# A change to a kernel

A Trainium2 kernel in raw Bass. Each change is traced through the code before it is run; then its result is given, and at the end why.

## The inputs

From the reference program:

~~~python
kernel_name = 'mk_flamingo_gated_d2_seqx_r8_421dc9'
~~~

The reference program's inputs, by name, type and shape:

~~~text
x: float32 [4, 256, 256]
ctx_1024: float32 [4, 256, 128]
mask_BxS2_bf1: bool [4, 256]
g_xattn: float32 [2]
g_ffn: float32 [2]
L0_xattn_in_proj_w: float32 [256, 128]
L0_xattn_conv_w: float32 [256, 1, 4]
L0_xattn_conv_b: float32 [256]
L0_xattn_x_proj_w: float32 [40, 256]
L0_xattn_dt_proj_w: float32 [256, 8]
L0_xattn_dt_proj_b: float32 [256]
L0_xattn_A_log: float32 [256, 16]
L0_xattn_D: float32 [256]
L0_ffn_gate_w: float32 [64, 256]
L0_ffn_wg: float32 [64, 256, 96]
L0_ffn_wu: float32 [64, 256, 96]
L0_ffn_wd: float32 [64, 96, 256]
L1_xattn_Wq: float32 [256, 2048]
L1_xattn_Wk: float32 [128, 1024]
L1_xattn_Wv: float32 [128, 1024]
L1_xattn_Wo: float32 [2048, 256]
L1_ffn_w1: float32 [1024, 256]
L1_ffn_b1: float32 [1024]
L1_ffn_ln_g: float32 [1024]
L1_ffn_ln_b: float32 [1024]
L1_ffn_w2: float32 [256, 1024]
L1_ffn_b2: float32 [256]
~~~

## The kernel

This version passes the check below. Parts that the changes do not touch are left out, as marked.

~~~python
from contextlib import ExitStack
import concourse.bass as bass
from concourse import mybir
ALU = mybir.AluOpType
ACT = mybir.ActivationFunctionType
AX = mybir.AxisListType
F32 = mybir.dt.float32
F32R = mybir.dt.float32r
BF16 = mybir.dt.bfloat16
I32 = mybir.dt.int32
U32 = mybir.dt.uint32
U8 = mybir.dt.uint8
P = 128
class Chain:
    def __init__(self, engine, sem):
        self.engine, self.sem, self.base, self.n = engine, sem, 0, 0
    def step(self, ins):
        self.n += 1
        ins.then_inc(self.sem, 1)
    def wait(self, back=0):
        self.engine.wait_ge(self.sem, self.base + self.n - back)
    def link(self, ins):
        self.step(ins)
        self.wait()
B, L, H, DM = 4, 256, 256, 128
NT = B * L // P
NS, NCONV, DTR = 16, 4, 8
DT = H // P
E, K, CAP, I = 64, 8, 64, 96
SLOTS = E * CAP
NH, NKV, DH = 16, 8, 128
FI = 1024
FT = FI // P
EPS = 1e-5
MAGIC = 12582912.0
GROUP = 4
RING = 4
NG = E // GROUP
NPAIR = E // 2
PAD = NCONV - 1
MASKED = -1e30
def build_program(nc, t, out):
    with ExitStack() as ctx:
        mamba_scope = ExitStack()
        def sb(name, shape, dt=F32, scope=ctx):
            return scope.enter_context(nc.sbuf_tensor(name, shape, dt))
        def sem(name):
            return ctx.enter_context(nc.semaphore(name))
        ps = ctx.enter_context(nc.psum_tensor("ps", [P, 8, 512], F32))
        xin = nc.dram_tensor("expert_in", (SLOTS, H), F32, kind="Internal").ap()
        eout = nc.dram_tensor("expert_out", (SLOTS + 1, H), F32, kind="Internal").ap()
        ident = sb("ident", [P, P])
        identb = sb("identb", [P, P], BF16)
        ones = sb("ones", [P, P])
        onesb = sb("onesb", [P, P], BF16)
        before = sb("before", [P, P], BF16)
        mhalf = sb("mhalf", [P, 8])
        x = sb("x", [P, NT, H])
        xn = sb("xn", [P, NT, H])
# ... lines 60 to 62 left out
        tg = sb("tg", [P, 4])
        stats = sb("stats", [P, NT, 6])
        mv = sb("mv", [P, NT, 2])
# ... lines 66 to 75 left out
        def msb(name, shape, dt=F32):
            return sb(name, shape, dt, mamba_scope)
# ... lines 78 to 129 left out
        w1T = sb("w1T", [P, 2, FI], BF16)
        w2T = sb("w2T", [P, FT, H], BF16)
        wmean = sb("wmean", [P, 2])
# ... lines 133 to 141 left out
        def psb(name, shape, dt=F32):
            return sb(name, shape, dt, prep_scope)
# ... lines 144 to 153 left out
        G = sb("G", [P, 2, K, H])
        xb = ebuf[:, 0:2 * H].rearrange("p (a h) -> p a h", a=2)
# ... lines 156 to 173 left out
        flat_a = wgu[:].rearrange("p a b c d -> p (a b c d)")
        flat_b = wdn[:].rearrange("p a b c -> p (a b c)")
        hbuf = flat_a[:, 0:2 * FI].rearrange("p (a n) -> p a n", a=2)
        sqbuf = flat_a[:, 2 * FI:3 * FI]
        lng, lnb, b1v = (flat_a[:, k * FI:(k + 1) * FI] for k in (3, 4, 5))
        b2v = flat_b[:, 0:H]
        xq = flat_b[:, H:2 * H].bitcast(BF16)[:, 0:H]
        xqT = flat_b[:, 2 * H:3 * H].bitcast(BF16)[:, 0:H]
        hq = flat_b[:, 3 * H:5 * H].bitcast(BF16)
        hqT = flat_b[:, 5 * H:7 * H].bitcast(BF16)
        yb = flat_b[:, 7 * H:9 * H].rearrange("p (a n) -> p a n", a=2)
        fs = sb("fs", [P, 16])
        d_ctx, d_win, d_small, d_x = sem("d_ctx"), sem("d_win"), sem("d_small"), sem("d_x")
        d_zero, d_attn, d_ffn = sem("d_zero"), sem("d_attn"), sem("d_ffn")
        d_w = [sem(f"d_w{k}") for k in range(RING)]
# ... lines 189 to 205 left out
        logits_ready, lsub_ready, pexp_ready = sem("logits_ready"), sem("lsub_ready"), sem("pexp_ready")
        chosen_ready, pos_ready, idx_ready = sem("chosen_ready"), sem("pos_ready"), sem("idx_ready")
        dve_steps, act_steps, pool_steps = sem("dve_steps"), sem("act_steps"), sem("pool_steps")
        d_out = [sem("d_out0"), sem("d_out1")]
        d_vec = sem("d_vec")
        d_xe = [sem(f"d_xe{k}") for k in range(4)]
        d_eo = [sem(f"d_eo{k}") for k in range(2)]
# ... lines 213 to 228 left out
        pT_in_psum, pT_hi, pT_ready = sem("pT_in_psum"), sem("pT_hi"), sem("pT_ready")
        av_done, o_hi, o_ready, o_added = sem("av_done"), sem("o_hi"), sem("o_ready"), sem("o_added")
        x3_ready = sem("x3_ready")
        f_ve, f_root, f_xn, f_sq = sem("f_ve"), sem("f_root"), sem("f_xn"), sem("f_sq")
        f_q, f_qT, f_qTr, f_h, f_hs, f_act = (sem("f_q"), sem("f_qT"), sem("f_qTr"), sem("f_h"), sem("f_hs"),
                                              sem("f_act"))
        f_hn, f_sq2, f_hq, f_hqT, f_hqTr, f_y, f_out = (sem("f_hn"), sem("f_sq2"), sem("f_hq"), sem("f_hqT"),
                                                        sem("f_hqTr"), sem("f_y"), sem("f_out"))
        mb_ready = sem("mb_ready")
        f_hs1, f_steps = sem("f_hs1"), sem("f_steps")
        comb_steps, ln_steps, inv_steps = sem("comb_steps"), sem("ln_steps"), sem("inv_steps")
        block = ctx.enter_context(nc.Block())
        def wait_count(engine, s, n):
            if not isinstance(n, int) or n > 0:
                engine.wait_ge(s, n)
        def bank(k):
            return ps[:, k, :]
        def cols(ap, a, b):
            return ap[:, a:b]
        @block.sync
        def _(sp_):
            dma = sp_.dma_start
            dma(ctx_tm[:], t["ctx_1024"].rearrange("b (c p) d -> p (b c) d", p=P)).then_inc(d_ctx, 16)
            with nc.allow_non_contiguous_dma(reason="a few hundred values"):
                dma(win[:], t["L0_xattn_in_proj_w"].rearrange("(t p) d -> p t d", p=P)).then_inc(d_win, 16)
                dma(convw[:], t["L0_xattn_conv_w"].rearrange("(t p) a k -> p t (a k)", p=P)).then_inc(d_win, 16)
                dma(xpw[:], t["L0_xattn_x_proj_w"]).then_inc(d_small, 16)
                dma(dtw[:], t["L0_xattn_dt_proj_w"].rearrange("(t p) r -> p t r", p=P)).then_inc(d_small, 16)
                dma(gw_nat[:], t["L0_ffn_gate_w"]).then_inc(d_small, 16)
                dma(convb[:], t["L0_xattn_conv_b"].rearrange("(t p) -> p t", p=P)).then_inc(d_small, 16)
                dma(dtb[:], t["L0_xattn_dt_proj_b"].rearrange("(t p) -> p t", p=P)).then_inc(d_small, 16)
                dma(dskip[:], t["L0_xattn_D"].rearrange("(t p) -> p t", p=P)).then_inc(d_small, 16)
                dma(alog[:], t["L0_xattn_A_log"].rearrange("(t p) n -> p t n", p=P)).then_inc(d_small, 16)
                dma(gates[:, 0:2], t["g_xattn"].partition_broadcast(P)).then_inc(d_small, 16)
                dma(gates[:, 2:4], t["g_ffn"].partition_broadcast(P)).then_inc(d_small, 16)
            dma(x[:], t["x"].rearrange("b (c p) h -> p (b c) h", p=P)).then_inc(d_x, 16)
            dma(mk8[:].rearrange("p b l -> p (b l)"),
                t["mask"].rearrange("b l -> (b l)").partition_broadcast(P)).then_inc(d_small, 16)
            sp_.wait_ge(zeros_ready, 1)
            for k in range(4):
                dma(xin[1024 * k:1024 * (k + 1)].rearrange("(p r) h -> p (r h)", p=P), zeros[:]).then_inc(d_zero, 16)
            dma(eout[SLOTS:SLOTS + 1], zeros[0:1, 0:H]).then_inc(d_zero, 16)
            def weights(group, slot, wait):
                if wait is not None:
                    sp_.wait_ge(down_done, wait)
                es = slice(group * GROUP, group * GROUP + GROUP) if isinstance(group, int) else \
                    bass.ds(group * GROUP, GROUP)
                for k, name in enumerate(("L0_ffn_wg", "L0_ffn_wu")):
                    dma(wgu[:, slot, k], t[name][es].rearrange("e (p j) i -> p e (j i)", j=2)).then_inc(d_w[slot], 16)
                dma(wdn[0:I, slot], t["L0_ffn_wd"][es].rearrange("e i h -> i e h")).then_inc(d_w[slot], 16)
            for g in range(RING):
                weights(g, g, None)
            sp_.wait_ge(idx_ready, 2)
            dma(wk, t["L1_xattn_Wk"]).then_inc(d_attn, 16)
            dma(wvv, t["L1_xattn_Wv"]).then_inc(d_attn, 16)
            dma(wq[:], t["L1_xattn_Wq"].rearrange("(j p) n -> p j n", p=P)).then_inc(d_attn, 16)
            dma(wo[:], t["L1_xattn_Wo"].rearrange("(h p) n -> p h n", p=P)).then_inc(d_attn, 16)
            dma(w1, t["L1_ffn_w1"].rearrange("(c p) h -> p c h", p=P)).then_inc(d_ffn, 16)
            sp_.wait_ge(kvT_in_psum, 4)
            dma(w2[:], t["L1_ffn_w2"].rearrange("(c p) n -> p c n", p=P)).then_inc(d_ffn, 16)
            sp_.wait_ge(d_scat[0], 16 * 32)
            sp_.wait_ge(d_scat[1], 16 * 32)
            sp_.wait_ge(wtern_ready, 1)
            def rows(p, j, wait):
                if wait is not None:
                    sp_.wait_ge(xeT_in_psum, wait)
                at = slice(P * p, P * p + P) if isinstance(p, int) else bass.ds(P * p, P)
                dma(xe[:, j % 4], xin[at]).then_inc(d_xe[j % 4], 16)
            for p in range(4):
                rows(p, p, None)
# ... lines 299 to 306 left out
            feed(NPAIR // 8 - 1, True)
            sp_.wait_ge(down_done, NPAIR)
            for dst, name in ((b1v, "L1_ffn_b1"), (lng, "L1_ffn_ln_g"), (lnb, "L1_ffn_ln_b"), (b2v, "L1_ffn_b2")):
                dma(dst, t[name].partition_broadcast(P)).then_inc(d_vec, 16)
            out_rows = out.rearrange("b (c p) h -> (b c) p h", p=P)
            def store(c, k):
                sp_.wait_ge(f_out, c + 1)
                dst = out_rows[c] if isinstance(c, int) else \
                    out_rows[bass.ds(c, 1)].rearrange("a p h -> (a p) h")
                dma(dst, yb[:, k, :]).then_inc(d_out[k], 16)
            with sp_.Fori(0, NT // 2) as r:
                for k in range(2):
                    store(2 * r + k, k)
            for k in range(2):
                sp_.wait_ge(d_out[k], 16 * (NT // 2))
                sp_.wait_ge(d_eo[k], 16 * (NPAIR // 2))
            sp_.wait_ge(d_zero, 80)
        @block.gpsimd
        def _(pool):
            chain = Chain(pool, pool_steps)
            nc.gpsimd.memset(ident[:], 0.0).then_inc(pool_steps, 1)
            nc.gpsimd.memset(ones[:], 1.0).then_inc(pool_steps, 1)
            nc.gpsimd.memset(onesb[:], 1.0).then_inc(pool_steps, 1)
            nc.gpsimd.memset(picks[:], 0.0).then_inc(pool_steps, 1)
            chain.n = 4
            chain.wait()
            chain.link(nc.gpsimd.affine_select(out=ident[:], in_=ident[:], compare_op=ALU.not_equal, fill=1.0, base=0,
                                               pattern=[[-1, P]], channel_multiplier=1))
            nc.gpsimd.tensor_copy(identb[:], ident[:]).then_inc(consts_ready, 1)
            nc.gpsimd.affine_select(out=before[:], in_=onesb[:], compare_op=ALU.is_gt, fill=0.0, base=0,
                                    pattern=[[1, P]], channel_multiplier=-1).then_inc(consts_ready, 1)
            nc.gpsimd.memset(mhalf[:], -0.5).then_inc(consts_ready, 1)
            for part in (0, 64, 96):
                chain.link(nc.gpsimd.affine_select(out=picks[:], in_=picks[:], compare_op=ALU.not_equal, fill=1.0,
                                                   base=-part, pattern=[[-1, 32]], channel_multiplier=1))
            nc.gpsimd.tensor_copy(sel[:], picks[:].unsqueeze(2).to_broadcast([P, 32, P])).then_inc(sel_ready, 1)
            nc.gpsimd.iota(iota_e[:], [[1, E]], base=0, channel_multiplier=0,
                           allow_small_or_imprecise_dtypes=True).then_inc(consts_ready, 1)
            nc.gpsimd.iota(iota_slot[:], [[CAP, E]], base=0, channel_multiplier=0,
                           allow_small_or_imprecise_dtypes=True).then_inc(consts_ready, 1)
            pool.wait_ge(consts_ready, 3)
            pool.wait_ge(ve_ready, 1)
            nc.gpsimd.tensor_tensor(rstd[:], ve[:], mhalf[:], ALU.pow).then_inc(rstd_ready, 1)
            pool.wait_ge(d_zero, 80)
            for hb in range(2):
                pool.wait_ge(ve_ready, 2 + hb)
                nc.gpsimd.tensor_tensor(rstd[:, 4 * hb:4 * hb + 4], ve[:, 4 * hb:4 * hb + 4], mhalf[:, 0:4],
                                        ALU.pow).then_inc(rstd_ready, 1)
                pool.wait_ge(idx_ready, hb + 1)
                pool.wait_ge(xn_ready, 4 * (hb + 1))
                for c in range(4 * hb, 4 * hb + 4):
                    for k in range(K):
                        nc.gpsimd.indirect_dma_start(
                            xin, bass.IndirectOffsetOnAxis(ap=idx_s[:, c * K + k:c * K + k + 1], axis=0),
                            xn[:, c, :], None, bounds_check=SLOTS - 1, oob_is_err=False).then_inc(d_scat[hb], 16)
            def put(p, j):
                pool.wait_ge(eo_ready, p + 1)
                at = slice(P * p, P * p + P) if isinstance(p, int) else bass.ds(P * p, P)
                pool.dma_start(eout[at], eo[:, j % 2]).then_inc(d_eo[j % 2], 16)
            with pool.Fori(0, NPAIR // 2) as r:
                for j in range(2):
                    put(2 * r + j, j)
            for k in range(2):
                pool.wait_ge(d_eo[k], 16 * (NPAIR // 2))
            pool.wait_ge(mn_ready, 2 * NKV)
            pool.wait_ge(wternT_ready, 4)
            def gather(b, cc, k):
                if cc == 0 and k == 0:
                    pool.wait_ge(idx_here, b + 1)
                    nc.gpsimd.tensor_tensor(spare_pool[:], mhalf[:, 0:2], mhalf[:, 0:2], ALU.mult)
                nc.gpsimd.indirect_dma_start(
# ... lines 378 to 380 left out
            def root3(b):
                pool.wait_ge(ve3_ready, b + 1)
                nc.gpsimd.tensor_tensor(rstd3[:], ve3[:], mhalf[:, 0:2], ALU.pow)\
                    .then_inc(rstd3_ready, 1)
            def normalise(b, h):
                i = NH * b + h
                pool.wait_ge(p_inv, i + 1)
                wait_count(pool, pT_in_psum, i - 1)
                nc.gpsimd.tensor_tensor(pn[:, h % 2], pr[:, h % 2],
                                        pinv[:, h % 2, :].unsqueeze(2).to_broadcast([P, 2, L]), ALU.mult)\
                    .then_inc(p_ready, 1)
            def attend(b, first, last):
                for h in range(NH):
                    if not last and h == 13:
                        root3(b + 1)
                    if not (first and h == 0):
                        normalise(b, h - 1)
                    if not last and h < K:
                        for k in range(2):
                            gather(b + 1, h // 4, 2 * (h % 4) + k)
                if last:
                    normalise(b, NH - 1)
# ... lines 403 to 407 left out
            with pool.Fori(1, B - 1) as b:
                attend(b, False, False)
            attend(B - 1, False, True)
            with pool.Fori(0, NT) as c:
                for k, at in enumerate((0, 1, 2, 1)):
                    pool.wait_ge(f_ve, 4 * c + k + 1)
                    nc.gpsimd.tensor_tensor(fs[:, 4 + at:5 + at], fs[:, at:at + 1], mhalf[:, 0:1], ALU.pow)\
                        .then_inc(f_root, 1)
        @block.scalar
        def _(act):
            chain = Chain(act, act_steps)
            A = nc.scalar.activation
# ... lines 420 to 424 left out
            for d in range(DT):
                act.wait_ge(winT_in_psum, d + 1)
                A(winT[:, d], bank(2 + d).rearrange("p (k e) -> p k e", k=NCONV), ACT.Copy).then_inc(winT_ready, 1)
            act.wait_ge(d_small, 160)
            for d in range(DT):
# ... lines 430 to 437 left out
            last.then_inc(sz_ready, 1)
            A(tg[:], gates[:], ACT.Tanh).then_inc(tg_ready, 1)
            A(amat[:], alog[:], ACT.Exp).then_inc(a_exp, 1)
            for d in range(DT):
# ... lines 442 to 488 left out
            def turn(p, j):
                act.wait_ge(xeT_in_psum, p + 1)
                if not isinstance(p, int) or p > 1:
                    act.wait_ge(gu_done, p - 1)
                A(xeT[:, j % 2].rearrange("p a b -> p (a b)"), bank(j % 2)[:, 0:2 * P], ACT.Copy).then_inc(xeT_ready, 1)
# ... lines 494 to 510 left out
            def context_high(b):
                wait_count(act, s_done, NH * b)
                A(cT[0][:], ctxT[:, bass.ds(b, 1), PAD:].rearrange("p a l -> p (a l)"), ACT.Copy).then_inc(c_hi, 1)
            def context_rows_high(b):
                wait_count(act, av_done, NH * b)
                A(cS[0][:], ctx_tm[:, bass.ds(2 * b, 2), :], ACT.Copy).then_inc(cs_hi, 1)
            def norm_high(b):
                act.wait_ge(xnT3_in_psum, b + 1)
                A(xnT3[0][:].rearrange("p a b -> p (a b)"), bank(0), ACT.Copy).then_inc(xnT3_hi, 1)
            def keep_x2(b):
                act.wait_ge(combined, 2 * b + 2)
                A(x[:, bass.ds(2 * b, 2), :], xb, ACT.Copy).then_inc(x2_kept, 1)
            def q_high(b, h):
                i = NH * b + h
                act.wait_ge(q_done, i + 1)
                wait_count(act, s_done, i - 1)
                A(qT[0][:, h % 2], bank(0)[:, 0:L], ACT.Copy).then_inc(q_hi, 1)
            def exps(b, h):
                i = NH * b + h
# ... lines 530 to 535 left out
            def pT_high(b, h):
                i = NH * b + h
                act.wait_ge(pT_in_psum, i + 1)
                wait_count(act, av_done, i - 1)
                A(pT[0][:, h % 2].rearrange("p a b -> p (a b)"), bank(3 + h % 2), ACT.Copy).then_inc(pT_hi, 1)
            def o_high(b, h):
                i = NH * b + h
                act.wait_ge(av_done, i + 1)
                wait_count(act, o_added, i - 1)
                A(oT[0][:, h % 2], bank(5)[:, 0:L], ACT.Copy).then_inc(o_hi, 1)
            def attend(b, first, last):
                for h in range(NH + 3 if last else NH):
                    if h == NH - 2 and not last:
                        norm_high(b + 1)
                    if h == 3 and not first:
                        context_rows_high(b)
                    if not (first and h < 2) and h < NH + 2:
                        pT_high(b, h - 2)
                    if h == NH - 1 and not last:
                        context_high(b + 1)
                    if not (first and h < 3):
                        o_high(b, h - 3)
                    if not (last and h + 2 >= NH):
                        q_high(b, h + 2)
                    if h < NH:
                        exps(b, h)
                    if h == NH - 3 and not last:
                        keep_x2(b + 1)
# ... lines 564 to 570 left out
            with act.Fori(1, B - 1) as b:
                attend(b, False, False)
            attend(B - 1, False, True)
            def ffn(c, k):
                act.wait_ge(f_xn, c + 1)
                A(sqbuf[:, 0:H], xn[:, k, :], ACT.Square, accum_out=fs[:, 8:9]).then_inc(f_sq, 1)
                act.wait_ge(f_qT, c + 1)
                A(xqT, bank(0).bitcast(BF16)[:, 0:H], ACT.Copy).then_inc(f_qTr, 1)
                act.wait_ge(f_h, c + 1)
                A(hbuf[:, k, :], hbuf[:, k, :], ACT.Silu).then_inc(f_hs, 1)
                act.wait_ge(f_hs, c + 1)
                A(hbuf[:, k, :], hbuf[:, k, :], ACT.Gelu).then_inc(f_act, 1)
                act.wait_ge(f_hn, c + 1)
                A(sqbuf, hbuf[:, k, :], ACT.Square, accum_out=fs[:, 9:10]).then_inc(f_sq2, 1)
                act.wait_ge(f_hqT, c + 1)
                A(hqT, bank(3).bitcast(BF16), ACT.Copy).then_inc(f_hqTr, 1)
            with act.Fori(0, NT // 2) as r:
                for k in range(2):
                    ffn(2 * r + k, k)
        @block.tensor
        def _(pe):
            pe.wait_ge(consts_ready, 1)
# ... lines 593 to 783 left out
            def mm3(o, lhs, rhs, start, stop):
                pe.matmul(o, lhs[0], rhs[0], start=start, stop=False)
                pe.matmul(o, lhs[0], rhs[1], start=False, stop=False)
                return pe.matmul(o, lhs[1], rhs[0], start=False, stop=stop)
# ... lines 788 to 845 left out
            def attend(b, first, last):
                for h in range(NH + 4 if last else NH):
                    if h == NH - 2 and not last:
                        turn_xn3(b + 1)
                    if not (first and h < 2) and h < NH + 2:
                        turn_p(b, h - 2)
                    if h < NH:
                        scores(b, h)
                    if not (first and h < 3) and h < NH + 3:
                        values(b, h - 3)
                    if not (last and h + 2 >= NH):
                        queries(b, h + 2)
                    if not (first and h < 4):
                        project(b, h - 4)
# ... lines 860 to 863 left out
            with pe.Fori(1, B - 1) as b:
                attend(b, False, False)
            attend(B - 1, False, True)
            def ffn(c):
                pe.wait_ge(f_q, c + 1)
                for j in range(2):
                    last = pe.transpose(bank(0).bitcast(BF16)[:, P * j:P * j + P], xq[:, P * j:P * j + P], identb[:])
                last.then_inc(f_qT, 1)
                pe.wait_ge(f_qTr, c + 1)
                for n in range(2):
                    for j in range(2):
                        last = pe.matmul(bank(1 + n), xqT[:, P * j:P * j + P], w1T[:, j, 512 * n:512 * n + 512],
                                         start=(j == 0), stop=(j == 1))
                last.then_inc(f_hs1, 1)
                pe.wait_ge(f_hq, c + 1)
                for j in range(FT):
                    last = pe.transpose(bank(3).bitcast(BF16)[:, P * j:P * j + P], hq[:, P * j:P * j + P], identb[:])
                last.then_inc(f_hqT, 1)
                pe.wait_ge(f_hqTr, c + 1)
                for j in range(FT):
                    last = pe.matmul(ps[:, 4, 0:H], hqT[:, P * j:P * j + P], w2T[:, j, :],
                                     start=(j == 0), stop=(j == FT - 1))
                last.then_inc(f_y, 1)
            pe.wait_ge(x3_ready, B)
            with pe.Fori(0, NT) as c:
                ffn(c)
        @block.vector
        def _(dve):
            V = nc.vector
# ... lines 893 to 921 left out
            chain.wait()
            V.tensor_scalar(ve[:], mv[:, :, 1], EPS, None, ALU.add).then_inc(ve_ready, 1)
            dve.wait_ge(rstd_ready, 1)
            V.scalar_tensor_tensor(nmr[:], mv[:, :, 0], -1.0, rstd[:], ALU.mult, ALU.mult).then_inc(nmr_ready, 1)
            dve.wait_ge(xdbl_done, 2)
            xdbl = ps[:, 4:6, :].rearrange("p a b -> p (a b)")
# ... lines 928 to 934 left out
            dve.wait_ge(a_exp, 1)
            V.tensor_scalar(amat[:], amat[:], -1.0, None, ALU.mult).then_inc(a_ready, 1)
            for d in range(DT):
                dve.wait_ge(sp_exp, d + 1)
# ... lines 939 to 1105 left out
            def hold():
                V.memset(spare[:, 0:1], 0.0)
# ... lines 1108 to 1135 left out
            def next_indices(b):
                V.tensor_copy(idx_b[:], idx_g[:, bass.ds(2 * b * K, 2 * K)]).then_inc(idx_here, 1)
# ... lines 1138 to 1147 left out
            def low(dst, src, hi, s):
                V.tensor_tensor(dst, src, hi.bitcast(F32), ALU.subtract).then_inc(s, 1)
            def batch_mask(b):
                wait_count(dve, s_masked, NH * b)
                V.tensor_copy(mb[:], mbias[:, bass.ds(b, 1), :].rearrange("p a l -> p (a l)")).then_inc(mb_ready, 1)
            def context_low(b):
                dve.wait_ge(c_hi, b + 1)
                low(cT[1][:], ctxT[:, bass.ds(b, 1), PAD:].rearrange("p a l -> p (a l)"), cT[0][:], c_ready)
# ... lines 1156 to 1207 left out
            def attend(b, first, last):
                if not last:
                    next_indices(b + 1)
                for h in range(NH + 3 if last else NH):
                    if h == NH - 2 and not last:
                        norm_low(b + 1)
                    if h == 3 and not first:
                        context_rows_low(b)
                    if h == 4 and not first:
                        add_attention(b - 1)
                    if not (first and h < 1) and h < NH + 1:
                        inverse(b, h - 1)
                    if not (first and h < 2) and h < NH + 2:
                        pT_low(b, h - 2)
                    if h < NH:
                        masked(b, h)
                    if h == NH - 1 and not last:
                        batch_mask(b + 1)
                        context_low(b + 1)
                    if not (first and h < 3):
                        o_low(b, h - 3)
                    if not (last and h + 2 >= NH):
                        q_low(b, h + 2)
                    if 5 <= h < 13 and not last:
                        for k in range(2):
                            add_choice(b + 1, (h - 5) // 4, 2 * ((h - 5) % 4) + k)
                    if h in (9, 12) and not last:
                        add_experts(b + 1, h // 12)
                    if h == 13 and not last:
                        norm3(b + 1)
                if last:
                    add_attention(b)
# ... lines 1240 to 1257 left out
            dve.wait_ge(xnT3_in_psum, B)
            dve.wait_ge(d_vec, 64)
            chain.link(V.tensor_scalar(wmean[:], wmean[:], 1.0 / 127.0, None, ALU.mult))
            def quantise(link, src, dst, root, amax, which):
                link(V.tensor_scalar(fs[:, 12:13], amax, root, 1e-5, ALU.mult, ALU.max))
                link(V.reciprocal(fs[:, 10:11], fs[:, 12:13]))
                link(V.tensor_scalar(fs[:, 10:11], fs[:, 10:11], 127.0, None, ALU.mult))
                link(V.tensor_scalar(fs[:, 11:12], fs[:, 12:13], wmean[:, which:which + 1], None, ALU.mult))
                link(V.tensor_scalar(src, src, root, fs[:, 10:11], ALU.mult, ALU.mult))
                link(V.tensor_scalar(src, src, MAGIC, MAGIC, ALU.add, ALU.subtract))
                return V.tensor_scalar(dst, src, 127.0, -128.0, ALU.min, ALU.max)
            def ffn(c, k):
                per = 23
                n = [0]
                def link(ins):
                    n[0] += 1
                    ins.then_inc(f_steps, 1)
                    dve.wait_ge(f_steps, per * c + n[0])
                xc = x[:, bass.ds(c, 1), :].rearrange("p a h -> p (a h)")
                xf = xb[:, k, :]
                link(V.tensor_copy(xf, xc))
                link(V.bn_stats(stats[:, 0, :], xf))
                hold()
                link(V.bn_aggr(mv[:, 0, :], stats[:, 0, :]))
                V.tensor_scalar(fs[:, 0:1], mv[:, 0, 1:2], EPS, None, ALU.add).then_inc(f_ve, 1)
                dve.wait_ge(f_root, 4 * c + 1)
                V.tensor_scalar(xn[:, k, :], xf, mv[:, 0, 0:1], fs[:, 4:5], ALU.subtract, ALU.mult).then_inc(f_xn, 1)
                dve.wait_ge(f_xn, c + 1)
                link(V.tensor_reduce(fs[:, 13:14], xn[:, k, :], AX.X, ALU.max, apply_absolute_value=True))
                dve.wait_ge(f_sq, c + 1)
                V.tensor_scalar(fs[:, 1:2], fs[:, 8:9], 1.0 / H, EPS, ALU.mult, ALU.add).then_inc(f_ve, 1)
                dve.wait_ge(f_root, 4 * c + 2)
                quantise(link, xn[:, k, :], xq, fs[:, 5:6], fs[:, 13:14], 0).then_inc(f_q, 1)
                dve.wait_ge(f_hs1, c + 1)
                for j in range(2):
                    last = V.scalar_tensor_tensor(hbuf[:, k, 512 * j:512 * j + 512], bank(1 + j), fs[:, 11:12],
                                                  b1v[:, 512 * j:512 * j + 512], ALU.mult, ALU.add)
                last.then_inc(f_h, 1)
                dve.wait_ge(f_act, c + 1)
                for j in range(2):
                    link(V.bn_stats(stats[:, j, :], hbuf[:, k, 512 * j:512 * j + 512]))
                hold()
                link(V.bn_aggr(mv[:, 1, :], stats[:, 0:2, :].rearrange("p a b -> p (a b)")))
                V.tensor_scalar(fs[:, 2:3], mv[:, 1, 1:2], EPS, None, ALU.add).then_inc(f_ve, 1)
                dve.wait_ge(f_root, 4 * c + 3)
                link(V.tensor_scalar(hbuf[:, k, :], hbuf[:, k, :], mv[:, 1, 0:1], fs[:, 6:7], ALU.subtract, ALU.mult))
                link(V.tensor_tensor(hbuf[:, k, :], hbuf[:, k, :], lng, ALU.mult))
                V.tensor_tensor(hbuf[:, k, :], hbuf[:, k, :], lnb, ALU.add).then_inc(f_hn, 1)
                dve.wait_ge(f_hn, c + 1)
                link(V.tensor_reduce(fs[:, 13:14], hbuf[:, k, :], AX.X, ALU.max, apply_absolute_value=True))
                dve.wait_ge(f_sq2, c + 1)
                V.tensor_scalar(fs[:, 1:2], fs[:, 9:10], 1.0 / FI, EPS, ALU.mult, ALU.add).then_inc(f_ve, 1)
                dve.wait_ge(f_root, 4 * c + 4)
                quantise(link, hbuf[:, k, :], hq, fs[:, 5:6], fs[:, 13:14], 1).then_inc(f_hq, 1)
                dve.wait_ge(f_y, c + 1)
                if not isinstance(c, int) or c > 1:
                    dve.wait_ge(d_out[k], 8 * (c - k))
                link(V.scalar_tensor_tensor(yb[:, k, :], ps[:, 4, 0:H], fs[:, 11:12], b2v, ALU.mult, ALU.add))
                V.scalar_tensor_tensor(yb[:, k, :], yb[:, k, :], tg[:, 3:4], xf, ALU.mult, ALU.add).then_inc(f_out, 1)
                assert n[0] == per, n[0]
            for k in range(2):
                ffn(k, k)
            with dve.Fori(1, NT // 2) as r:
                for k in range(2):
                    ffn(2 * r + k, k)
def kernel(**inputs):
    import numpy as np
    import concourse.bacc as bacc
    from concourse.bass_utils import run_bass_kernel_spmd
    nc = bacc.Bacc("TRN2", target_bir_lowering=False, num_devices=1)
    arrays, tensors = {}, {}
    for name, value in inputs.items():
        a = np.ascontiguousarray(value)
        key = "mask" if name == "mask_BxS2_bf1" else name
        if key == "mask":
            a = a.view(np.uint8)
        arrays[f"in_{key}"] = a
        tensors[key] = nc.dram_tensor(f"in_{key}", a.shape, mybir.dt.from_np(a.dtype), kind="ExternalInput").ap()
    out = nc.dram_tensor("out_0", (B, L, H), F32, kind="ExternalOutput").ap()
    build_program(nc, tensors, out)
    r = run_bass_kernel_spmd(nc, [arrays], core_ids=[0])
    return r.results[0]["out_0"]
~~~

## The check

Each version is built for the chip and then run in the instruction-level simulator with its race detector on. The run must end, and the outputs must be finite and agree with the reference within bounds. A version can fail by a data race, a semaphore race, a deadlock, NaN or inf, wrong values, a read of memory that it has not written, or a refusal by the build. The simulator fills memory that was never written with NaN and refuses most reads of bytes that still belong to an earlier tile. The race detector takes semaphore waits and drains, with what follows from them, as order. Queue order serves between TensorE's matmuls and transposes, except in the row-tile case below; on another engine it does not order a compute instruction's write after an earlier compute instruction's read, whatever the distance. It also counts as data races, when nothing orders them, two engines on one PSUM bank and 32-partition quadrant, reads included; two matmuls from different row tiles of one tiling mode into one bank and quadrant; and two Pool instructions in which different Q7 cores both read or both write the same 16 partitions, the cores being counted from each operand's start partition. A wait on an engine's compute instruction covers its earlier compute instructions. Most reads of SBUF or PSUM bytes last written under another tensor's name are refused, padding included.

## Change 1, to the kernel above

~~~diff
--- before.py
+++ after.py
@@ -177,12 +177,19 @@
         sqbuf = flat_a[:, 2 * FI:3 * FI]
         lng, lnb, b1v = (flat_a[:, k * FI:(k + 1) * FI] for k in (3, 4, 5))
         b2v = flat_b[:, 0:H]
-        xq = flat_b[:, H:2 * H].bitcast(BF16)[:, 0:H]
-        xqT = flat_b[:, 2 * H:3 * H].bitcast(BF16)[:, 0:H]
-        hq = flat_b[:, 3 * H:5 * H].bitcast(BF16)
-        hqT = flat_b[:, 5 * H:7 * H].bitcast(BF16)
-        yb = flat_b[:, 7 * H:9 * H].rearrange("p (a n) -> p a n", a=2)
-        fs = sb("fs", [P, 16])
+        xq = flat_b[:, H:2 * H].bitcast(BF16)
+        xqT = flat_b[:, 2 * H:3 * H].bitcast(BF16)
+        hq = flat_b[:, 3 * H:7 * H].bitcast(BF16)
+        hqT = flat_b[:, 7 * H:11 * H].bitcast(BF16)
+        yb = flat_b[:, 11 * H:13 * H].rearrange("p (a n) -> p a n", a=2)
+        fve = sb("fve", [P, 2, 2])
+        frt = sb("frt", [P, 2, 2])
+        fms = sb("fms", [P, 2, 2])
+        frm = sb("frm", [P, 2, 2])
+        famax = sb("famax", [P, 2, 2])
+        fqs = sb("fqs", [P, 2, 2])
+        fback = sb("fback", [P, 2, 2])
+        fsq = sb("fsq", [P, 2])
         d_ctx, d_win, d_small, d_x = sem("d_ctx"), sem("d_win"), sem("d_small"), sem("d_x")
         d_zero, d_attn, d_ffn = sem("d_zero"), sem("d_attn"), sem("d_ffn")
         d_w = [sem(f"d_w{k}") for k in range(RING)]
@@ -206,7 +213,7 @@
         logits_ready, lsub_ready, pexp_ready = sem("logits_ready"), sem("lsub_ready"), sem("pexp_ready")
         chosen_ready, pos_ready, idx_ready = sem("chosen_ready"), sem("pos_ready"), sem("idx_ready")
         dve_steps, act_steps, pool_steps = sem("dve_steps"), sem("act_steps"), sem("pool_steps")
-        d_out = [sem("d_out0"), sem("d_out1")]
+        d_out = sem("d_out")
         d_vec = sem("d_vec")
         d_xe = [sem(f"d_xe{k}") for k in range(4)]
         d_eo = [sem(f"d_eo{k}") for k in range(2)]
@@ -229,13 +236,16 @@
         pT_in_psum, pT_hi, pT_ready = sem("pT_in_psum"), sem("pT_hi"), sem("pT_ready")
         av_done, o_hi, o_ready, o_added = sem("av_done"), sem("o_hi"), sem("o_ready"), sem("o_added")
         x3_ready = sem("x3_ready")
-        f_ve, f_root, f_xn, f_sq = sem("f_ve"), sem("f_root"), sem("f_xn"), sem("f_sq")
-        f_q, f_qT, f_qTr, f_h, f_hs, f_act = (sem("f_q"), sem("f_qT"), sem("f_qTr"), sem("f_h"), sem("f_hs"),
-                                              sem("f_act"))
-        f_hn, f_sq2, f_hq, f_hqT, f_hqTr, f_y, f_out = (sem("f_hn"), sem("f_sq2"), sem("f_hq"), sem("f_hqT"),
-                                                        sem("f_hqTr"), sem("f_y"), sem("f_out"))
+        f_var = [sem("f_var0"), sem("f_var1")]
+        f_root = [sem("f_root0"), sem("f_root1")]
+        f_rms = [sem("f_rms0"), sem("f_rms1")]
+        f_rms_root = [sem("f_rms_root0"), sem("f_rms_root1")]
+        f_q, f_qT_in_psum, f_qT, f_h_done = sem("f_q"), sem("f_qT_in_psum"), sem("f_qT"), sem("f_h_done")
+        f_h, f_silu, f_act, f_hn, f_sq = sem("f_h"), sem("f_silu"), sem("f_act"), sem("f_hn"), sem("f_sq")
+        f_hq, f_hqT_in_psum, f_hqT, f_y, f_out = (sem("f_hq"), sem("f_hqT_in_psum"), sem("f_hqT"), sem("f_y"),
+                                                  sem("f_out"))
         mb_ready = sem("mb_ready")
-        f_hs1, f_steps = sem("f_hs1"), sem("f_steps")
+        f_front, f_back, f_end = sem("f_front"), sem("f_back"), sem("f_end")
         comb_steps, ln_steps, inv_steps = sem("comb_steps"), sem("ln_steps"), sem("inv_steps")
         block = ctx.enter_context(nc.Block())
         def wait_count(engine, s, n):
@@ -308,17 +318,12 @@
             sp_.wait_ge(down_done, NPAIR)
             for dst, name in ((b1v, "L1_ffn_b1"), (lng, "L1_ffn_ln_g"), (lnb, "L1_ffn_ln_b"), (b2v, "L1_ffn_b2")):
                 dma(dst, t[name].partition_broadcast(P)).then_inc(d_vec, 16)
-            out_rows = out.rearrange("b (c p) h -> (b c) p h", p=P)
-            def store(c, k):
-                sp_.wait_ge(f_out, c + 1)
-                dst = out_rows[c] if isinstance(c, int) else \
-                    out_rows[bass.ds(c, 1)].rearrange("a p h -> (a p) h")
-                dma(dst, yb[:, k, :]).then_inc(d_out[k], 16)
-            with sp_.Fori(0, NT // 2) as r:
-                for k in range(2):
-                    store(2 * r + k, k)
+            out_rows = out.rearrange("b (c p) h -> b p c h", p=P)
+            with sp_.Fori(0, B) as b:
+                sp_.wait_ge(f_out, b + 1)
+                dma(out_rows[bass.ds(b, 1)].rearrange("a p c h -> (a p) c h"), yb).then_inc(d_out, 16)
+            sp_.wait_ge(d_out, 16 * B)
             for k in range(2):
-                sp_.wait_ge(d_out[k], 16 * (NT // 2))
                 sp_.wait_ge(d_eo[k], 16 * (NPAIR // 2))
             sp_.wait_ge(d_zero, 80)
         @block.gpsimd
@@ -408,11 +413,16 @@
             with pool.Fori(1, B - 1) as b:
                 attend(b, False, False)
             attend(B - 1, False, True)
-            with pool.Fori(0, NT) as c:
-                for k, at in enumerate((0, 1, 2, 1)):
-                    pool.wait_ge(f_ve, 4 * c + k + 1)
-                    nc.gpsimd.tensor_tensor(fs[:, 4 + at:5 + at], fs[:, at:at + 1], mhalf[:, 0:1], ALU.pow)\
-                        .then_inc(f_root, 1)
+            def roots(b, which):
+                for here, src, done, dst in ((f_var, fve, f_root, frt), (f_rms, fms, f_rms_root, frm)):
+                    pool.wait_ge(here[which], b + 1)
+                    nc.gpsimd.tensor_tensor(dst[:, which, :], src[:, which, :], mhalf[:, 0:2], ALU.pow)\
+                        .then_inc(done[which], 1)
+            roots(0, 0)
+            with pool.Fori(0, B - 1) as b:
+                roots(b + 1, 0)
+                roots(b, 1)
+            roots(B - 1, 1)
         @block.scalar
         def _(act):
             chain = Chain(act, act_steps)
@@ -571,22 +581,30 @@
             with act.Fori(1, B - 1) as b:
                 attend(b, False, False)
             attend(B - 1, False, True)
-            def ffn(c, k):
-                act.wait_ge(f_xn, c + 1)
-                A(sqbuf[:, 0:H], xn[:, k, :], ACT.Square, accum_out=fs[:, 8:9]).then_inc(f_sq, 1)
-                act.wait_ge(f_qT, c + 1)
-                A(xqT, bank(0).bitcast(BF16)[:, 0:H], ACT.Copy).then_inc(f_qTr, 1)
-                act.wait_ge(f_h, c + 1)
-                A(hbuf[:, k, :], hbuf[:, k, :], ACT.Silu).then_inc(f_hs, 1)
-                act.wait_ge(f_hs, c + 1)
-                A(hbuf[:, k, :], hbuf[:, k, :], ACT.Gelu).then_inc(f_act, 1)
-                act.wait_ge(f_hn, c + 1)
-                A(sqbuf, hbuf[:, k, :], ACT.Square, accum_out=fs[:, 9:10]).then_inc(f_sq2, 1)
-                act.wait_ge(f_hqT, c + 1)
-                A(hqT, bank(3).bitcast(BF16), ACT.Copy).then_inc(f_hqTr, 1)
-            with act.Fori(0, NT // 2) as r:
-                for k in range(2):
-                    ffn(2 * r + k, k)
+            def gelu_silu(b):
+                act.wait_ge(f_h, b + 1)
+                for k in range(2):
+                    A(hbuf[:, k, :], hbuf[:, k, :], ACT.Silu).then_inc(f_silu, 1)
+                for k in range(2):
+                    act.wait_ge(f_silu, 2 * b + k + 1)
+                    A(hbuf[:, k, :], hbuf[:, k, :], ACT.Gelu).then_inc(f_act, 1)
+            def turned(b):
+                act.wait_ge(f_qT_in_psum, b + 1)
+                A(xqT, bank(0).bitcast(BF16)[:, 0:2 * H], ACT.Copy).then_inc(f_qT, 1)
+            def squares(b):
+                for k in range(2):
+                    act.wait_ge(f_hn, 2 * b + k + 1)
+                    A(sqbuf, hbuf[:, k, :], ACT.Square, accum_out=fsq[:, k:k + 1]).then_inc(f_sq, 1)
+                for k in range(2):
+                    act.wait_ge(f_hqT_in_psum, 2 * b + k + 1)
+                    A(hqT[:, FI * k:FI * k + FI], bank(5 + k).bitcast(BF16), ACT.Copy).then_inc(f_hqT, 1)
+            turned(0)
+            gelu_silu(0)
+            with act.Fori(0, B - 1) as b:
+                turned(b + 1)
+                squares(b)
+                gelu_silu(b + 1)
+            squares(B - 1)
         @block.tensor
         def _(pe):
             pe.wait_ge(consts_ready, 1)
@@ -864,29 +882,40 @@
             with pe.Fori(1, B - 1) as b:
                 attend(b, False, False)
             attend(B - 1, False, True)
-            def ffn(c):
-                pe.wait_ge(f_q, c + 1)
-                for j in range(2):
-                    last = pe.transpose(bank(0).bitcast(BF16)[:, P * j:P * j + P], xq[:, P * j:P * j + P], identb[:])
-                last.then_inc(f_qT, 1)
-                pe.wait_ge(f_qTr, c + 1)
-                for n in range(2):
+            def into(b):
+                pe.wait_ge(f_q, b + 1)
+                for k in range(2):
                     for j in range(2):
-                        last = pe.matmul(bank(1 + n), xqT[:, P * j:P * j + P], w1T[:, j, 512 * n:512 * n + 512],
-                                         start=(j == 0), stop=(j == 1))
-                last.then_inc(f_hs1, 1)
-                pe.wait_ge(f_hq, c + 1)
-                for j in range(FT):
-                    last = pe.transpose(bank(3).bitcast(BF16)[:, P * j:P * j + P], hq[:, P * j:P * j + P], identb[:])
-                last.then_inc(f_hqT, 1)
-                pe.wait_ge(f_hqTr, c + 1)
-                for j in range(FT):
-                    last = pe.matmul(ps[:, 4, 0:H], hqT[:, P * j:P * j + P], w2T[:, j, :],
-                                     start=(j == 0), stop=(j == FT - 1))
+                        last = pe.transpose(bank(0).bitcast(BF16)[:, H * k + P * j:H * k + P * j + P],
+                                            xq[:, H * k + P * j:H * k + P * j + P], identb[:])
+                last.then_inc(f_qT_in_psum, 1)
+                pe.wait_ge(f_qT, b + 1)
+                for k in range(2):
+                    for n in range(2):
+                        for j in range(2):
+                            last = pe.matmul(bank(1 + 2 * k + n), xqT[:, H * k + P * j:H * k + P * j + P],
+                                             w1T[:, j, 512 * n:512 * n + 512], start=(j == 0), stop=(j == 1))
+                last.then_inc(f_h_done, 1)
+            def out_of(b):
+                for k in range(2):
+                    pe.wait_ge(f_hq, 2 * b + k + 1)
+                    for j in range(FT):
+                        at = FI * k + P * j
+                        last = pe.transpose(bank(5 + k).bitcast(BF16)[:, P * j:P * j + P], hq[:, at:at + P], identb[:])
+                    last.then_inc(f_hqT_in_psum, 1)
+                for k in range(2):
+                    pe.wait_ge(f_hqT, 2 * b + k + 1)
+                    for j in range(FT):
+                        at = FI * k + P * j
+                        last = pe.matmul(ps[:, 7, H * k:H * k + H], hqT[:, at:at + P], w2T[:, j, :],
+                                         start=(j == 0), stop=(j == FT - 1))
                 last.then_inc(f_y, 1)
             pe.wait_ge(x3_ready, B)
-            with pe.Fori(0, NT) as c:
-                ffn(c)
+            into(0)
+            with pe.Fori(0, B - 1) as b:
+                into(b + 1)
+                out_of(b)
+            out_of(B - 1)
         @block.vector
         def _(dve):
             V = nc.vector
@@ -1258,68 +1287,122 @@
             dve.wait_ge(xnT3_in_psum, B)
             dve.wait_ge(d_vec, 64)
             chain.link(V.tensor_scalar(wmean[:], wmean[:], 1.0 / 127.0, None, ALU.mult))
-            def quantise(link, src, dst, root, amax, which):
-                link(V.tensor_scalar(fs[:, 12:13], amax, root, 1e-5, ALU.mult, ALU.max))
-                link(V.reciprocal(fs[:, 10:11], fs[:, 12:13]))
-                link(V.tensor_scalar(fs[:, 10:11], fs[:, 10:11], 127.0, None, ALU.mult))
-                link(V.tensor_scalar(fs[:, 11:12], fs[:, 12:13], wmean[:, which:which + 1], None, ALU.mult))
-                link(V.tensor_scalar(src, src, root, fs[:, 10:11], ALU.mult, ALU.mult))
-                link(V.tensor_scalar(src, src, MAGIC, MAGIC, ALU.add, ALU.subtract))
-                return V.tensor_scalar(dst, src, 127.0, -128.0, ALU.min, ALU.max)
-            def ffn(c, k):
-                per = 23
+            def steps_of(s, per, b):
                 n = [0]
-                def link(ins):
+                def step(ins):
                     n[0] += 1
-                    ins.then_inc(f_steps, 1)
-                    dve.wait_ge(f_steps, per * c + n[0])
-                xc = x[:, bass.ds(c, 1), :].rearrange("p a h -> p (a h)")
-                xf = xb[:, k, :]
-                link(V.tensor_copy(xf, xc))
-                link(V.bn_stats(stats[:, 0, :], xf))
+                    assert n[0] <= per
+                    ins.then_inc(s, 1)
+                def sync():
+                    dve.wait_ge(s, per * b + n[0])
+                return step, sync
+            def scales(step, sync, w):
+                step(V.tensor_tensor(famax[:, w, :], famax[:, w, :], frm[:, w, :], ALU.mult))
+                sync()
+                step(V.tensor_scalar(famax[:, w, :], famax[:, w, :], 1e-5, None, ALU.max))
+                sync()
+                step(V.reciprocal(fqs[:, w, :], famax[:, w, :]))
+                step(V.tensor_scalar(fback[:, w, :], famax[:, w, :], wmean[:, w:w + 1], None, ALU.mult))
+                sync()
+                step(V.scalar_tensor_tensor(fqs[:, w, :], fqs[:, w, :], 127.0, frm[:, w, :], ALU.mult, ALU.mult))
+                sync()
+            def front(b):
+                step, sync = steps_of(f_front, 18, b)
+                step(V.tensor_copy(xb, x[:, bass.ds(2 * b, 2), :]))
+                sync()
+                for k in range(2):
+                    step(V.bn_stats(stats[:, k, :], xb[:, k, :]))
+                sync()
                 hold()
-                link(V.bn_aggr(mv[:, 0, :], stats[:, 0, :]))
-                V.tensor_scalar(fs[:, 0:1], mv[:, 0, 1:2], EPS, None, ALU.add).then_inc(f_ve, 1)
-                dve.wait_ge(f_root, 4 * c + 1)
-                V.tensor_scalar(xn[:, k, :], xf, mv[:, 0, 0:1], fs[:, 4:5], ALU.subtract, ALU.mult).then_inc(f_xn, 1)
-                dve.wait_ge(f_xn, c + 1)
-                link(V.tensor_reduce(fs[:, 13:14], xn[:, k, :], AX.X, ALU.max, apply_absolute_value=True))
-                dve.wait_ge(f_sq, c + 1)
-                V.tensor_scalar(fs[:, 1:2], fs[:, 8:9], 1.0 / H, EPS, ALU.mult, ALU.add).then_inc(f_ve, 1)
-                dve.wait_ge(f_root, 4 * c + 2)
-                quantise(link, xn[:, k, :], xq, fs[:, 5:6], fs[:, 13:14], 0).then_inc(f_q, 1)
-                dve.wait_ge(f_hs1, c + 1)
-                for j in range(2):
-                    last = V.scalar_tensor_tensor(hbuf[:, k, 512 * j:512 * j + 512], bank(1 + j), fs[:, 11:12],
-                                                  b1v[:, 512 * j:512 * j + 512], ALU.mult, ALU.add)
+                for k in range(2):
+                    step(V.bn_aggr(mv[:, k, :], stats[:, k, :]))
+                sync()
+                V.tensor_scalar(fve[:, 0, :], mv[:, 0:2, 1], EPS, None, ALU.add).then_inc(f_var[0], 1)
+                dve.wait_ge(f_root[0], b + 1)
+                for k in range(2):
+                    step(V.tensor_scalar(xn[:, k, :], xb[:, k, :], mv[:, k, 0:1], frt[:, 0, k:k + 1],
+                                         ALU.subtract, ALU.mult))
+                step(V.tensor_tensor(fms[:, 0, :], mv[:, 0:2, 1], frt[:, 0, :], ALU.mult))
+                sync()
+                step(V.tensor_tensor(fms[:, 0, :], fms[:, 0, :], frt[:, 0, :], ALU.mult))
+                sync()
+                V.tensor_scalar(fms[:, 0, :], fms[:, 0, :], EPS, None, ALU.add).then_inc(f_rms[0], 1)
+                step(V.tensor_reduce(famax[:, 0, :], xn[:, 0:2, :], AX.X, ALU.max, apply_absolute_value=True))
+                sync()
+                dve.wait_ge(f_rms_root[0], b + 1)
+                scales(step, sync, 0)
+                for k in range(2):
+                    last = V.tensor_scalar(xn[:, k, :], xn[:, k, :], fqs[:, 0, k:k + 1], MAGIC, ALU.mult, ALU.add)
+                step(last)
+                sync()
+                flat = xn[:, 0:2, :].rearrange("p a h -> p (a h)")
+                step(V.tensor_scalar(flat, flat, MAGIC, 127.0, ALU.subtract, ALU.min))
+                sync()
+                V.tensor_scalar(xq, flat, -128.0, None, ALU.max).then_inc(f_q, 1)
+            def hidden(b):
+                dve.wait_ge(f_h_done, b + 1)
+                for k in range(2):
+                    for j in range(2):
+                        last = V.scalar_tensor_tensor(hbuf[:, k, 512 * j:512 * j + 512], bank(1 + 2 * k + j),
+                                                      fback[:, 0, k:k + 1], b1v[:, 512 * j:512 * j + 512],
+                                                      ALU.mult, ALU.add)
                 last.then_inc(f_h, 1)
-                dve.wait_ge(f_act, c + 1)
-                for j in range(2):
-                    link(V.bn_stats(stats[:, j, :], hbuf[:, k, 512 * j:512 * j + 512]))
+            def back(b):
+                step, sync = steps_of(f_back, 18, b)
+                for k in range(2):
+                    dve.wait_ge(f_act, 2 * b + k + 1)
+                    for j in range(2):
+                        step(V.bn_stats(stats[:, 2 + 2 * k + j, :], hbuf[:, k, 512 * j:512 * j + 512]))
+                sync()
                 hold()
-                link(V.bn_aggr(mv[:, 1, :], stats[:, 0:2, :].rearrange("p a b -> p (a b)")))
-                V.tensor_scalar(fs[:, 2:3], mv[:, 1, 1:2], EPS, None, ALU.add).then_inc(f_ve, 1)
-                dve.wait_ge(f_root, 4 * c + 3)
-                link(V.tensor_scalar(hbuf[:, k, :], hbuf[:, k, :], mv[:, 1, 0:1], fs[:, 6:7], ALU.subtract, ALU.mult))
-                link(V.tensor_tensor(hbuf[:, k, :], hbuf[:, k, :], lng, ALU.mult))
-                V.tensor_tensor(hbuf[:, k, :], hbuf[:, k, :], lnb, ALU.add).then_inc(f_hn, 1)
-                dve.wait_ge(f_hn, c + 1)
-                link(V.tensor_reduce(fs[:, 13:14], hbuf[:, k, :], AX.X, ALU.max, apply_absolute_value=True))
-                dve.wait_ge(f_sq2, c + 1)
-                V.tensor_scalar(fs[:, 1:2], fs[:, 9:10], 1.0 / FI, EPS, ALU.mult, ALU.add).then_inc(f_ve, 1)
-                dve.wait_ge(f_root, 4 * c + 4)
-                quantise(link, hbuf[:, k, :], hq, fs[:, 5:6], fs[:, 13:14], 1).then_inc(f_hq, 1)
-                dve.wait_ge(f_y, c + 1)
-                if not isinstance(c, int) or c > 1:
-                    dve.wait_ge(d_out[k], 8 * (c - k))
-                link(V.scalar_tensor_tensor(yb[:, k, :], ps[:, 4, 0:H], fs[:, 11:12], b2v, ALU.mult, ALU.add))
-                V.scalar_tensor_tensor(yb[:, k, :], yb[:, k, :], tg[:, 3:4], xf, ALU.mult, ALU.add).then_inc(f_out, 1)
-                assert n[0] == per, n[0]
-            for k in range(2):
-                ffn(k, k)
-            with dve.Fori(1, NT // 2) as r:
-                for k in range(2):
-                    ffn(2 * r + k, k)
+                for k in range(2):
+                    step(V.bn_aggr(mv[:, 2 + k, :], stats[:, 2 + 2 * k:4 + 2 * k, :].rearrange("p a b -> p (a b)")))
+                sync()
+                V.tensor_scalar(fve[:, 1, :], mv[:, 2:4, 1], EPS, None, ALU.add).then_inc(f_var[1], 1)
+                for k in range(2):
+                    step(V.scalar_tensor_tensor(hbuf[:, k, :], hbuf[:, k, :], mv[:, 2 + k, 0:1], lng,
+                                                ALU.subtract, ALU.mult))
+                dve.wait_ge(f_root[1], b + 1)
+                sync()
+                for k in range(2):
+                    V.scalar_tensor_tensor(hbuf[:, k, :], hbuf[:, k, :], frt[:, 1, k:k + 1], lnb,
+                                           ALU.mult, ALU.add).then_inc(f_hn, 1)
+                dve.wait_ge(f_hn, 2 * b + 2)
+                step(V.tensor_reduce(famax[:, 1, :], hbuf[:], AX.X, ALU.max, apply_absolute_value=True))
+                dve.wait_ge(f_sq, 2 * b + 2)
+                V.tensor_scalar(fms[:, 1, :], fsq[:], 1.0 / FI, EPS, ALU.mult, ALU.add).then_inc(f_rms[1], 1)
+                dve.wait_ge(f_rms_root[1], b + 1)
+                sync()
+                scales(step, sync, 1)
+                for k in range(2):
+                    last = V.tensor_scalar(hbuf[:, k, :], hbuf[:, k, :], fqs[:, 1, k:k + 1], MAGIC, ALU.mult, ALU.add)
+                step(last)
+                sync()
+                for k in range(2):
+                    step(V.tensor_scalar(hbuf[:, k, :], hbuf[:, k, :], MAGIC, 127.0, ALU.subtract, ALU.min))
+                    sync()
+                    V.tensor_scalar(hq[:, FI * k:FI * k + FI], hbuf[:, k, :], -128.0, None, ALU.max)                        .then_inc(f_hq, 1)
+            def finish(b):
+                dve.wait_ge(f_y, b + 1)
+                wait_count(dve, d_out, 16 * b)
+                for k in range(2):
+                    last = V.scalar_tensor_tensor(yb[:, k, :], ps[:, 7, H * k:H * k + H], fback[:, 1, k:k + 1], b2v,
+                                                  ALU.mult, ALU.add)
+                last.then_inc(f_end, 1)
+                dve.wait_ge(f_end, b + 1)
+                V.scalar_tensor_tensor(yb, yb, tg[:, 3:4], x[:, bass.ds(2 * b, 2), :], ALU.mult, ALU.add)                    .then_inc(f_out, 1)
+            def turn(b):
+                front(b + 1)
+                back(b)
+                hidden(b + 1)
+                finish(b)
+            front(0)
+            hidden(0)
+            turn(0)
+            with dve.Fori(1, B - 1) as b:
+                turn(b)
+            back(B - 1)
+            finish(B - 1)
 def kernel(**inputs):
     import numpy as np
     import concourse.bacc as bacc
~~~

### Trace

1. The hunks, in order.
 - Views of `flat_b`: `xq`, `xqT` become 2H bf16 wide, `hq`, `hqT` 2·FI bf16, and `yb` moves to `11 * H:13 * H`. `fs` becomes eight small tiles.
 - Semaphores: one `d_out`, pairs `f_var`, `f_root`, `f_rms`, `f_rms_root`, and `f_front`, `f_back`, `f_end` for `f_steps`.
 - SP: four stores, one per batch.
 - Pool: `roots(b, which)` in a skewed order.
 - ACT: `turned`, `gelu_silu`, `squares`.
 - PE: `into` (banks 0 to 4), `out_of` (banks 5 to 7).
 - DVE: `steps_of`, `scales`, `front`, `hidden`, `back`, `finish`, `turn`, with both counts stated as 18.

2. Do the views fit? The weight slots have RING = 4, GROUP = 4 and width H, so `flat_b` holds 4·4·256 = 4096 floats = 16H; the last view ends at 13H. `flat_a` holds 4·2·4·192 = 6144 = 6·FI, which ends where `b1v` ends. `xq` is H floats = 512 bf16, matching `flat` at 2·256. `hq` is 4H floats = 2048 bf16 = 2·FI. No two views overlap. The new tiles take 7·16 + 8 = 120 bytes where `fs` took 64. Growth is small.

3. Semaphores: the removed names are 4 + 6 + 7 + 2 + 2 = 21, and the new ones 8 + 4 + 5 + 5 + 3 + 1 = 26. Five more; the Trainium skill's overview gives 256 on the core, of which some are reserved.

4. Operands in the first front: `mv[:, 0:2, 1]` is [P,2], as are `fve[:, 0, :]` and `frt[:, 0, :]`. The reduce over [P,2,256] along X gives [P,2]. Pool's pow has only SBUF operands. Each matmul output is 512 fp32, one bank; `ps[:, 7, H * k:H * k + H]` stays within bank 7. `stats` indices reach 5 and `mv` indices 3, both under NT = 8. Legal.

5. Could `front(0)` race with attention? DVE waits `xnT3_in_psum` at B before it, and PE waits `x3_ready` at B before `into(0)`. The lines of `add_attention` and `norm3` are left out; the printed waits are retained. Inside `front(0)`: copy, `sync()`, two bn_stats, `sync()`, `hold()`, two bn_aggr, `sync()`, then `fve` with `f_var[0]`. Pool waits for 1 and raises `f_root[0]`. The `xn` writes are steps 6 and 7, followed by a sync before the reduce reads them. `fms` has a sync before each in-place operation. Ordered.

6. Does `front(0)` reach its end? Every sync there waits for 18·0 + n after exactly n increments. `f_rms_root[0]` is produced by Pool's `roots(0, 0)` after `f_rms[0]` = 1. It ends with `f_q` = 1. PE transposes into bank 0, `f_qT_in_psum` = 1; ACT copies, `f_qT` = 1; PE fills banks 1 to 4, `f_h_done` = 1; `hidden(0)` raises `f_h`. DVE then enters `turn(0)`, whose first call is `front(1)`.

7. Is the constant 18 the number of steps in one `front`? The wait is `dve.wait_ge(s, per * b + n[0])`, so from b = 1 it must equal the count exactly. The `step` calls:
 - copy: 1
 - bn_stats, k = 0, 1: 3
 - bn_aggr, k = 0, 1: 5
 - the two `xn` subtract-multiply writes: 7
 - `fms` times `frt`, twice: 9
 - `tensor_reduce` into `famax`: 10
 - `scales`: product, max, reciprocal, `fback`, `fqs`: 15
 - `step(last)` once, outside the k loop: 16
 - `flat` subtract and min: 17
 The `fve`, last `fms` and `xq` operations increment `f_var`, `f_rms` and `f_q` instead. The total is 17.

8. Might something else increment `f_front`? The name is new with this diff, so no left-out unchanged line uses it, and no added line but `steps_of(f_front, 18, b)` does. `hold()` takes no step function. The old count supports that: in the old `ffn`, 3 + 1 + 6 + 2 + 1 + 2 + 1 + 6 + 1 = 23 = `per` with `hold()` counted as none. `assert n[0] <= per` sees 17 <= 18, so the build does not object; the old assertion demanded equality.

9. Run `front(1)`. `f_front` stands at 17. The copy into `xb` increments it to 18. The following `sync()` waits for 18·1 + 1 = 19. The next increment, from bn_stats, lies behind this wait on the same DVE queue, so 19 is never reached.

10. What the other engines do then: PE's `into(1)` waits `f_q` >= 2, which only the end of `front(1)` gives. ACT's `turned(1)`, after the activations of `gelu_silu(0)`, waits `f_qT_in_psum` >= 2. Pool's `roots(1, 0)` waits `f_var[0]` >= 2. SP waits `f_out` >= 1, given only by `finish(0)`, behind `front(1)`. None can feed DVE; `f_front` has no other producer.

11. The same count for `back`: 4 bn_stats, 2 bn_aggr (6), 2 subtract-multiplies (8), reduce (9), `scales` (14), `step(last)` (15), two in the final k loop (17). Again 17 against 18, but execution never gets to `back(1)`, nor even `back(0)`.

12. Is any race met before the stop? `hidden(0)` reads banks 1 to 4 after `f_h_done`, while PE is stopped at `f_q`. ACT's Silu and Gelu on `hbuf` follow `f_h` and `f_silu`. The copy in `front(1)` overwrites `xb`, whose last readers, steps 6 and 7, were covered by a sync. `fback[:, 0, :]`, read by `hidden(0)`, is not rewritten before the stuck wait. All closed.

13. Weighing: the views, shapes, banks and first-trip orders hold. The one fault is the stride of 18 for 17 increments, certain on every schedule and met at the first sync of `front(1)`. The forecast is that DVE stops waiting for 19 with 18 present, and the run hangs.

Verdict before the run: it deadlocks (chance of passing: 2 in 100).

### Result

The version deadlocked.

~~~text
DeadlockException: Deadlock detected!
simulate(): machine quiescent with 44 timeline(s) still parked — deadlock:
  core 0 I-1938: parked on SemWait { wait: SyncWait { sync_type: semaphore, id: 231, ant_name: Some("f_qT_in_psum"), wait_mode: sem_ge_reg, wait_value: None, wait_reg: Some("Activation_tmp_1935") }, receive_overhead_ns: 8 }
  core 0 I-4807: parked on SemWait { wait: SyncWait { sync_type: semaphore, id: 230, ant_name: Some("f_q"), wait_mode: sem_ge_reg, wait_value: None, wait_reg: Some("PE_tmp_4804") }, receive_overhead_ns: 29 }
  core 0 I-6947: parked on SemWait { wait: SyncWait { sync_type: semaphore, id: 245, ant_name: Some("f_front"), wait_mode: sem_ge_imm, wait_value: Some(19), wait_reg: None }, receive_overhead_ns: 7 }
[cut]
~~~

## Trying a fix

Steps 7 and 9 found it: I-6947, DVE, waits for `f_front` at 19; step 11 has the twin in `back`. Both strides must be 17. Unblocking also exposes a write-after-read: `hidden(b + 1)` rewrites `hbuf[:, 1]` without awaiting the last `hq` operation, so `f_hq` must be awaited.

~~~diff
--- before.py
+++ after.py
@@ -1308,5 +1308,5 @@
                 sync()
             def front(b):
-                step, sync = steps_of(f_front, 18, b)
+                step, sync = steps_of(f_front, 17, b)
                 step(V.tensor_copy(xb, x[:, bass.ds(2 * b, 2), :]))
                 sync()
@@ -1342,4 +1342,5 @@
             def hidden(b):
                 dve.wait_ge(f_h_done, b + 1)
+                wait_count(dve, f_hq, 2 * b)
                 for k in range(2):
                     for j in range(2):
@@ -1349,5 +1350,5 @@
                 last.then_inc(f_h, 1)
             def back(b):
-                step, sync = steps_of(f_back, 18, b)
+                step, sync = steps_of(f_back, 17, b)
                 for k in range(2):
                     dve.wait_ge(f_act, 2 * b + k + 1)
~~~

With 17, every sync asks for exactly the increments already queued. `hidden(b)` now awaits the 2·b increments of `f_hq` that `back(0)` to `back(b - 1)` queued before it, so the wait cannot block, and `hbuf[:, 1]` is written only after its last reader. PE's `f_h_done` alone does not imply that. Later trips of every engine run for the first time; their counts balance, leaving left-out lines and an overlooked reuse as the risk. Chance of passing: 88 in 100.

The patched version failed with a data race.

~~~text
RaceCondition: Single-core race (core 0)
WRITE(wgu) without proper synchronization with prior op WRITE(wgu) which is Activation instruction #533, but this WRITE is only synchronized with Activation instructions through #531.
Prior Instruction I-1944 : ACT Activation wait:S[f_hn]>=R[Activation_tmp_1941] out=[dt.float32@wgu_set+2048:[[6144, 128], [1, 1024]], dt.float32@fsq_set:[[2, 128], [1, 1]]] in=[dt.float32@wgu_set:[[6144, 128], [1, 1024]], 0, 1, 0] func=ActivationFunctionType.Square  update:S[f_sq]++1
Current Instruction I-1948 : ACT Activation wait:S[f_hn]>=R[Activation_tmp_1945] out=[dt.float32@wgu_set+2048:[[6144, 128], [1, 1024]], dt.float32@fsq_set+1:[[2, 128], [1, 1]]] in=[dt.float32@wgu_set+1024:[[6144, 128], [1, 1024]], 0, 1, 0] func=ActivationFunctionType.Square  update:S[f_sq]++1
~~~

### A second try, on top of the first

The run gets past `f_front` at 19, so the stride fault is gone; it hid another. In the message, I-1944 and I-1948 are the two Square activations of `squares`. Both write their full result at `wgu_set+2048`, which is `sqbuf`; only `fsq`, at +0 and +1, differs. The second has the prior write #533 but is ordered only through #531. Its wait, `f_hn` at 2b + 2, comes from DVE, whose two `f_hn` writes never await the first Square. The change's `squares` loop, with one scratch view for both k, set this off. A repair must make the second Square await the first: `f_sq` at 2b + k. For k = 0, DVE's earlier wait on `f_sq` already gives that order. The remaining printed scratch writes have covering waits.

~~~diff
--- before.py
+++ after.py
@@ -595,4 +595,5 @@
                 for k in range(2):
                     act.wait_ge(f_hn, 2 * b + k + 1)
+                    act.wait_ge(f_sq, 2 * b + k)
                     A(sqbuf, hbuf[:, k, :], ACT.Square, accum_out=fsq[:, k:k + 1]).then_inc(f_sq, 1)
                 for k in range(2):
~~~

Before Square k of batch b, exactly 2b + k increments of `f_sq` are queued on ACT, so the wait is always met and covers the prior `sqbuf` write. DVE's wait at 2b + 2 is unchanged, and no cycle arises because ACT awaits only its own past. Code after this point, the `hq` transposes and the later trips, has not been shown clean; its printed reuses appear ordered. Chance of passing: 88 in 100.

The patched version passed the check.

The pass bears out the patched strides and the order between the two Squares; the patched version was not run on a chip. The `f_sq` wait cures the `sqbuf` race by ordering the second Square after the first. No printed line reads `sqbuf`, and DVE reads `fsq` only after both Squares, so the order of those two writes does not change the printed results: this second patch answers the race rule of the check, while the strides answer the hang. The second try's "must" is false: a separate scratch view per `k` would also separate the writes. No run tested the `f_hq` wait alone, so it is not proven. `assert n[0] <= per` remains loose.

## Why change 1 failed

The rule comes from the code: the per-call stride must equal the increments per call. Before the change, `per = 23` matched the steps and `assert n[0] == per, n[0]` demanded equality.

The second rule comes from the run: on ACT, queue order does not order two writes of the same bytes. Before the change, DVE awaited `f_sq` or `f_sq2` before it released the next Square.

A chip would hang too, since the threshold is unsatisfiable; the Trainium skill's hang page lists unsatisfiable semaphore waits as a usual cause.

The trace in hindsight. The forecast rests on the right cause of the hang. Steps 7 and 9 decided it and hold, and step 10's stuck ACT and PE waits match the message. Step 13 is false in "The one fault": the two Squares of one batch both write `sqbuf` with nothing between them, which the next run reported as a race. By the stated rule there is a third: `hidden(b + 1)` overwrites `hbuf[:, 1, :]`, and nothing orders that after the last `hq` operation of `back(b)` has read it. `f_h_done` comes from `into(b + 1)`, which PE runs before `out_of(b)`. No run showed that one; the patched version closes it with `wait_count(dve, f_hq, 2 * b)`. The step count in `back`, named in step 11, is also mended there. Step 5 rested partly on left-out `add_attention` and `norm3`.

To carry over. When a wait threshold is a hand-written step count times a loop index, recount the increments and demand equality, since the first trip works with any stride and an upper-bound assertion hides an excess. When such a fault stops the run early, still trace buffer reuse in the code behind it, scratch outputs that nobody reads included.
